# A change to a kernel

A Trainium2 kernel in Tile. Each change is traced through the code before it is run; then its result is given, and at the end why.

## The inputs

The reference program's inputs, by name, type and shape:

~~~text
L0_attn_a_x: float32 [4, 256, 256]
L0_attn_a_W_in: float32 [9248, 256]
L0_attn_a_conv_w: float32 [512, 1, 4]
L0_attn_a_conv_b: float32 [512]
L0_attn_a_A_log: float32 [32]
L0_attn_a_D_param: float32 [512]
L0_attn_a_dt_bias: float32 [32]
L0_attn_a_W_out: float32 [256, 512]
L0_attn_b_Wq: float32 [2048, 256]
L0_attn_b_Wk: float32 [2048, 256]
L0_attn_b_Wv: float32 [4096, 256]
L0_attn_b_Wo: float32 [256, 4096]
L0_attn_b_Wq_conv: float32 [2048, 128, 4]
L0_attn_b_bq_conv: float32 [2048]
L0_attn_b_Wk_conv: float32 [2048, 128, 4]
L0_attn_b_bk_conv: float32 [2048]
L0_attn_b_Wg: float32 [16, 256]
L0_attn_b_bg: float32 [16]
L0_attn_b_Wb: float32 [16, 256]
L0_attn_b_bb: float32 [16]
L0_ffn_gate_w: float32 [16, 256]
L0_ffn_sgate_w: float32 [1, 256]
L0_ffn_w13: float32 [16, 352, 256]
L0_ffn_w2: float32 [16, 256, 176]
L0_ffn_shared_gate_up_w: float32 [1408, 256]
L0_ffn_shared_down_w: float32 [256, 704]
~~~

## The kernel

This version passes the check below. Parts that the changes do not touch are left out, as marked.

~~~python
from contextlib import ExitStack
import concourse.bass as bass
import concourse.tile as tile
from concourse import mybir
from concourse._compat import with_exitstack
from concourse.ap import dram_disjoint_views
from concourse.masks import make_identity
F32 = mybir.dt.float32
FR = mybir.dt.float32r
BF = mybir.dt.bfloat16
I32 = mybir.dt.int32
AF = mybir.ActivationFunctionType
ALU = mybir.AluOpType
AX = mybir.AxisListType
P = 128
NB, SEQ, DM = 4, 256, 256
T = NB * SEQ
NT = T // P
KC = DM // P
MH, MHD, DI = 32, 16, 512
AH, VE = 16, 256
NE, TOPK, EI, SI = 16, 4, 176, 704
EH = EI // 2
NSH = (SI + P - 1) // P
SREST = SI % P
NSLOT = T * TOPK // P + NE - 1
SURE = T * TOPK // P + 4
NS2 = NSLOT + NSLOT % 2
MASKED = -1.0e30
@with_exitstack
def stack_kernel(
    ctx: ExitStack,
# ... lines 33 to 42 left out
    m_wout,
    a_wqk,
    a_wconv,
    a_bconv,
    a_wv,
# ... lines 48 to 55 left out
):
    nc = tc.nc
    const = ctx.enter_context(tc.tile_pool(name="const", bufs=1))
    resid = ctx.enter_context(tc.tile_pool(name="resid", bufs=1))
    small = ctx.enter_context(tc.tile_pool(name="small", bufs=1))
    wpool = ctx.enter_context(tc.tile_pool(name="wpool", bufs=3))
    dram = ctx.enter_context(tc.tile_pool(name="dram", bufs=1, space=bass.MemoryType.DRAM))
    psw = ctx.enter_context(tc.tile_pool(name="psw", bufs=4, space=bass.MemoryType.PSUM))
    psacc = ctx.enter_context(tc.tile_pool(name="psacc", bufs=1, space=bass.MemoryType.PSUM))
    def first(fn):
        def run(*args):
            with tc.high_priority(400):
                return fn(*args)
        return run
    def bank(name):
        return psw.tile([P, 512], F32, tag="bank", name=name)
    def acc_bank(j, name):
        return psacc.tile([P, 512], F32, tag=f"acc{j}", name=f"{name}_{j}")
    x = resid.tile([P, NT, DM], F32, tag="x", name="x")
    x_rows = x_in.rearrange("(t p) d -> p t d", p=P)
    for i in range(0, NT, 2):
        nc.sync.dma_start(x[:, i : i + 2, :], x_rows[:, i : i + 2, :])
    ident = const.tile([P, P], F32, tag="ident", name="ident")
    make_identity(nc, ident)
    upto = const.tile([P, P], F32, tag="upto", name="upto")
    nc.gpsimd.memset(upto, 1.0)
    nc.gpsimd.affine_select(
        out=upto, in_=upto, compare_op=ALU.is_ge, fill=0.0, base=0, pattern=[[1, P]], channel_multiplier=-1
    )
    after = const.tile([P, P], F32, tag="after", name="after")
    nc.gpsimd.memset(after, 1.0)
    nc.gpsimd.affine_select(
        out=after, in_=after, compare_op=ALU.is_gt, fill=0.0, base=0, pattern=[[-1, P]], channel_multiplier=1
    )
    fpool = rpool = None
    before = const.tile([P, P], BF, tag="before", name="before")
    nc.gpsimd.memset(before, 1.0)
    nc.gpsimd.affine_select(
        out=before, in_=before, compare_op=ALU.is_gt, fill=0.0, base=0, pattern=[[1, P]], channel_multiplier=-1
    )
    ones = const.tile([P, P], BF, tag="ones", name="ones")
    nc.gpsimd.memset(ones, 1.0)
    def counted(name, n, step, base, lane_step):
        ci = small.tile([P, n], I32, tag="counted", name=f"{name}_i", bufs=1)
        nc.gpsimd.iota(ci, pattern=[[step, n]], base=base, channel_multiplier=lane_step)
        c = const.tile([P, n], F32, tag=name, name=name)
        nc.vector.tensor_copy(c, ci)
        return c
    lane = counted("lane", P, 1, 0, 0)
    steps128 = counted("steps128", NT, P, 0, 0)
    pairno = counted("pairno", NT * TOPK, P, 1, 1)
    convw = const.tile([P, DI // P, 4], F32, tag="convw", name="convw")
    nc.gpsimd.dma_start(convw, m_convw)
    convb = const.tile([P, DI // P], F32, tag="convb", name="convb")
    nc.gpsimd.dma_start(convb, m_convb)
    dpar = const.tile([P, DI // P], F32, tag="dpar", name="dpar")
    nc.gpsimd.dma_start(dpar, m_d)
    dtb = const.tile([P, MH], F32, tag="dtb", name="dtb")
    nc.gpsimd.dma_start(dtb, m_dtb.partition_broadcast(P))
    alog = const.tile([P, MH], F32, tag="alog", name="alog")
    nc.gpsimd.dma_start(alog, m_alog.partition_broadcast(P))
    bbg = const.tile([P, 2 * AH], F32, tag="bbg", name="bbg")
    nc.gpsimd.dma_start(bbg, a_bbg.partition_broadcast(P))
    bconv = const.tile([P, 2, AH], F32, tag="bconv", name="bconv")
    nc.gpsimd.dma_start(bconv, a_bconv)
    def halves(hi, lo, src, hi_eng, lo_eng):
        (hi_eng.copy if hi_eng is nc.scalar else hi_eng.tensor_copy)(hi, src)
        lo_eng.tensor_sub(lo, src, hi)
    def pair(pool, shape, tag, name, bufs=None):
        kw = {} if bufs is None else {"bufs": bufs}
        return (
            pool.tile(shape, FR, tag=f"{tag}_h", name=f"{name}_h", **kw),
            pool.tile(shape, FR, tag=f"{tag}_l", name=f"{name}_l", **kw),
        )
    def load_split(shape, src, tag, name, hi_eng, lo_eng, bufs=3, sbufs=2, pool=wpool):
        st = pool.tile(shape, F32, tag=f"{tag}_s", name=f"{name}_s", bufs=sbufs)
        nc.sync.dma_start(st, src)
        w = pair(pool, shape, tag, name, bufs)
        halves(w[0], w[1], st, hi_eng, lo_eng)
        return w
    def mm3(ps, a, b, start, stop, **kw):
        nc.tensor.matmul(ps, a[0], b[0], start=start, stop=False, **kw)
        nc.tensor.matmul(ps, a[0], b[1], start=False, stop=False, **kw)
        nc.tensor.matmul(ps, a[1], b[0], start=False, stop=stop, **kw)
    def at(w, *idx):
        return (w[0][idx], w[1][idx])
    def small_w(src, n, name):
        return load_split([P, KC, n], src, f"sw{n}", name, nc.scalar, nc.vector, bufs=1, sbufs=1)
    class Normed:
        def __init__(self, tag, rows=None):
            self.tag, self.rows, self.T, self.tok = tag, rows, [None, None], [None] * NT
            self.mv = small.tile([P, NT, 2], F32, tag="ln_mv", name=f"mv_{tag}", bufs=2)
            self.rstd = small.tile([P, NT], F32, tag="ln_rstd", name=f"rstd_{tag}", bufs=2)
        @first
        def stats(self, half):
            tag, mv = self.tag, self.mv
            H = NT // 2
            s = slice(half * H, (half + 1) * H)
            for i in range(half * H, (half + 1) * H):
                st = small.tile([P, 6], F32, tag="ln_st", name=f"st_{tag}_{i}", bufs=3)
                nc.vector.bn_stats(st, x[:, i, :])
                nc.vector.bn_aggr(mv[:, i, :], st)
            ve = small.tile([P, H], F32, tag="ln_ve", name=f"ve_{tag}_{half}", bufs=2)
            nc.vector.tensor_scalar_add(ve, mv[:, s, 1], 1e-5)
            sd = small.tile([P, H], F32, tag="ln_sd", name=f"sd_{tag}_{half}", bufs=2)
            nc.scalar.activation(sd, ve, AF.Sqrt)
            r0 = small.tile([P, H], F32, tag="ln_r0", name=f"r0_{tag}_{half}", bufs=2)
            nc.vector.reciprocal(r0, sd)
            t = small.tile([P, H], F32, tag="ln_t", name=f"t_{tag}_{half}", bufs=2)
# ... lines 165 to 168 left out
            for i in range(half * H, (half + 1) * H):
                xn = small.tile([P, DM], F32, tag="xn", name=f"xn_{tag}_{i}", bufs=NT)
# ... lines 171 to 177 left out
        def turn(self, half):
            H = NT // 2
            xT = pair(resid, [P, KC, 512], f"xT{half}", f"xT_{self.tag}_{half}")
            for k in range(KC):
                pt = bank(f"pt_{self.tag}_{half}_{k}")
                for j in range(H):
                    nc.tensor.transpose(pt[:, bass.ts(j, P)], self.tok[half * H + j][:, k * P : (k + 1) * P], ident)
                halves(xT[0][:, k], xT[1][:, k], pt, nc.scalar, nc.vector)
            self.T[half] = xT
    def tokens_first(v, zT, first_row, n):
        rows = slice(first_row, first_row + n)
        for i in range(v.shape[1]):
            nc.tensor.transpose(v[:, i, :], zT[rows, bass.ts(i, P)], ident[rows, rows])
    def feature_proj(ps, xn, w, half):
        for k in range(KC):
            mm3(ps, w(k), at(xn.T[half], slice(None), k), k == 0, k == KC - 1)
    def narrow_proj(v, xn, w, n, half, name):
        ps = bank(name)
        feature_proj(ps, xn, lambda k: at(w, slice(None), k), half)
        zT = small.tile([n, 512], F32, tag="zT", name=f"{name}_s", bufs=1)
        nc.scalar.copy(zT, ps[:n, :])
        tokens_first(v[:, half * (NT // 2) : (half + 1) * (NT // 2), :], zT, 0, n)
    def log1p_exp_neg_abs(z, n, tag):
        def t(what):
            return small.tile([P, NT, n], F32, tag=f"l1p_{what}_{n}", name=f"{what}_{tag}")
# ... lines 203 to 213 left out
        nc.vector.tensor_mul(u, u, y)
        return u
    @first
    def tile_sums(g, nh, tag):
        res = []
        for what, tri in (("cum", upto), ("rest", after)):
            ps = bank(f"ps_{what}_{tag}")[:, : NT * nh].rearrange("p (t h) -> p t h", h=nh)
            nc.tensor.matmul(ps, tri, g, start=True, stop=True)
            s = small.tile([P, NT * MH], F32, tag=what, name=f"{what}_{tag}")
            s = s[:, : NT * nh].rearrange("p (t h) -> p t h", h=nh)
            nc.vector.tensor_copy(s, ps)
            res.append(s)
        return res
    @first
    def rows_to_dram(src, nh, dst, tag):
        flat = src.rearrange("p t h -> p (t h)")
        per = P // nh
        for g in range(NT * nh // P):
            ps = bank(f"ps_rt_{tag}_{g}")
            nc.tensor.transpose(ps[:, :P], flat[:, g * P : (g + 1) * P], ident)
            s = small.tile([P, P], F32, tag="rt", name=f"rt_{tag}_{g}", bufs=2)
            nc.vector.tensor_copy(s, ps[:, :P])
            for j in range(per):
                nc.sync.dma_start(dst[:, g * per + j, :], s[j * nh : (j + 1) * nh, :])
    def decays(dec, rows_d, cum, rest, h):
        rv = rows_d[h : h + 1].rearrange("h (b t) l -> h b t l", t=2)
        nc.sync.dma_start(dec[:, :, 0:2, :], rv.to_broadcast([P, NB, 2, P]))
        nc.sync.dma_start(dec[:, :, 2, :], rv[:, :, 1, :].to_broadcast([P, NB, P]))
        def cols(c, t):
            return c.rearrange("p (b t) h -> p b t h", t=2)[:, :, t, h : h + 1].to_broadcast([P, NB, P])
        for k, op, c, t in ((0, nc.vector.tensor_sub, cum, 0), (1, nc.vector.tensor_add, rest, 0), (2, nc.vector.tensor_sub, cum, 1)):
            op(dec[:, :, k, :], dec[:, :, k, :], cols(c, t))
        for k in (0, 2):
            diag = dec[:, :, k, :]
            nc.gpsimd.affine_select(
                out=diag,
                in_=diag,
                compare_op=ALU.is_ge,
                fill=MASKED,
                base=0,
                pattern=[[0, NB], [1, P]],
                channel_multiplier=-1,
            )
        nc.scalar.activation(dec, dec, AF.Exp)
    def scores(sc, dec, kT, qT, tag):
        for b in range(NB):
            ps = bank(f"sc_{tag}_{b}")
            first, second = bass.ds(b * SEQ, P), bass.ds(b * SEQ + P, P)
            nc.tensor.matmul(ps[:, :SEQ], kT[:, first], qT[:, bass.ts(b, SEQ)], start=True, stop=True)
            nc.tensor.matmul(ps[:, SEQ : SEQ + P], kT[:, second], qT[:, second], start=True, stop=True)
            nc.vector.tensor_mul(
                sc[:, b], ps[:, : SEQ + P].rearrange("p (k l) -> p k l", l=P), dec[:, b]
            )
    def add_transposed(acc, half, pool, tag):
        o = pool.tile([P, KC, 512], F32, tag="oT", name=f"oT_{tag}_{half}", bufs=1)
        for k in range(KC):
            (nc.scalar.copy if k else nc.vector.tensor_copy)(o[:, k], acc[k])
        for i2 in range(2):
            ps = bank(f"pt_{tag}_{half}_{i2}")
            i0 = half * 4 + i2 * 2
            for j in range(2):
                for k in range(KC):
                    nc.tensor.transpose(
                        ps[:, j * DM + k * P : j * DM + (k + 1) * P], o[:, k, bass.ts(2 * i2 + j, P)], ident
                    )
            nc.vector.tensor_add(x[:, i0 : i0 + 2, :], x[:, i0 : i0 + 2, :], ps.rearrange("p (t d) -> p t d", d=DM))
    def mixer_a(xn, nxt):
        NC4 = DI // P
        with ExitStack() as lctx:
            big = lctx.enter_context(tc.tile_pool(name="a_big", bufs=1))
            pro = tc.tile_pool(name="a_pro", bufs=2)
            work = pro.__enter__()
            valT = [big.tile([P, T], F32, tag=f"valT{c}", name=f"valT{c}") for c in range(NC4)]
            val = [big.tile([P, NT, 4, 48], F32, tag=f"val{c}", name=f"val{c}") for c in range(NC4)]
            gateT = [big.tile([P, T], F32, tag=f"gateT{c}", name=f"gateT{c}") for c in range(NC4)]
            for c in range(NC4):
                nc.gpsimd.memset(val[c][:, :, :, MHD : 2 * MHD], 0.0)
            wvg, vps = [None] * NC4, [None] * NC4
            def val_gate(c, half):
                if half == 0:
                    wvg[c] = load_split([P, 2, KC, P], m_wvg[c], "w512", f"wvg_{c}", nc.scalar, nc.vector)
                    vps[c] = work.tile([P, NB, SEQ + 3], F32, tag="vp", name=f"vp_{c}")
                    nc.gpsimd.memset(vps[c][:, :, 0:3], 0.0)
                w, vp = wvg[c], vps[c]
                ps = bank(f"ps_val_{c}_{half}")
                feature_proj(ps, xn, lambda k: at(w, slice(None), 0, k), half)
                nc.scalar.copy(vp[:, 2 * half : 2 * half + 2, 3:], ps.rearrange("p (b l) -> p b l", l=SEQ))
                ps = bank(f"ps_gate_{c}_{half}")
                feature_proj(ps, xn, lambda k: at(w, slice(None), 1, k), half)
                nc.scalar.activation(gateT[c][:, bass.ts(half, 512)], ps, AF.Silu)
            def convolve(c):
                vp = vps[c]
                acc = valT[c].rearrange("p (b l) -> p b l", l=SEQ)
                nc.vector.tensor_scalar(
                    acc, vp[:, :, 0:SEQ], convw[:, c, 0:1], convb[:, c : c + 1], ALU.mult, ALU.add
                )
                for j in range(1, 4):
                    nc.vector.scalar_tensor_tensor(
                        acc, vp[:, :, j : j + SEQ], convw[:, c, j : j + 1], acc, ALU.mult, ALU.add
                    )
                nc.scalar.activation(acc, acc, AF.Silu)
            def turn_values(c):
                for half in range(2):
                    pt = bank(f"pt_val_{c}_{half}")
                    for j in range(4):
                        nc.tensor.transpose(pt[:, bass.ts(j, P)], valT[c][:, bass.ts(4 * half + j, P)], ident)
                    pv = pt.rearrange("p (t g e d) -> p t g e d", t=4, e=2, d=MHD)
                    for e in range(2):
                        nc.vector.tensor_copy(
                            val[c][:, 4 * half : 4 * half + 4, :, 32 * e : 32 * e + MHD], pv[:, :, :, e, :]
                        )
            wdt = small_w(m_wdt, P, "wdt")
            zdt = acc_bank(0, "z_dt")[:, : NT * MH].rearrange("p (t n) -> p t n", n=MH)
            @first
            def log_decays():
                z = small.tile([P, NT, MH], F32, tag="z_dt", name="z_dt")
                nc.vector.tensor_add(z, zdt, dtb.unsqueeze(1).to_broadcast([P, NT, MH]))
                l1p = log1p_exp_neg_abs(z, MH, "dt")
                nc.vector.scalar_tensor_tensor(z, z, 0.0, l1p, ALU.max, ALU.add)
                ea = small.tile([P, MH], F32, tag="ea", name="ea")
                nc.scalar.activation(ea, alog, AF.Exp)
                nc.vector.scalar_tensor_tensor(
                    z, z, -1.0, ea.unsqueeze(1).to_broadcast([P, NT, MH]), ALU.mult, ALU.mult
                )
                return z
            xn.stats(0)
            xn.turn(0)
            xn.stats(1)
            val_gate(0, 0)
            narrow_proj(zdt, xn, wdt, MH, 0, "ps_dt_0")
            val_gate(1, 0)
            xn.turn(1)
            narrow_proj(zdt, xn, wdt, MH, 1, "ps_dt_1")
            z = log_decays()
# ... lines 348 to 354 left out
            cum_d = dram.tile([MH, NT, P], F32, tag="cum_a", name="cum_a")
# ... lines 356 to 363 left out
            work = lctx.enter_context(tc.tile_pool(name="a_work", bufs=2))
            def project(h):
                w = load_split([P, 2, KC, P], m_wbc[h], "w512", f"wbc_{h}", nc.scalar, nc.vector)
                dec = work.tile([P, NB, 3, P], F32, tag="dec", name=f"dec_{h}", bufs=5)
                decays(dec, cum_d, cum, rest, h)
                bc = []
                for s in range(2):
                    t = work.tile([P, T], F32, tag=f"bc{s}", name=f"bc{s}_{h}")
# ... lines 372 to 376 left out
                return h, dec, bc
            def score(h, dec, bc):
                scores(dec, dec, bc[0], bc[1], f"a{h}")
                return h, dec
# ... lines 381 to 397 left out
            def drain(pend):
                nonlocal group, yps
                group.append(score(*pend))
                if len(group) == 4:
# ... lines 402 to 406 left out
                    if p == 1:
                        for half in range(2):
                            cols = bass.ts(half, 512)
                            y = gateT[c][:, cols]
                            tmp = work.tile([P, 512], F32, tag="ytmp", name=f"ytmp_{c}_{half}", bufs=1)
# ... lines 412 to 453 left out
    def route(tag, lg):
        nk = NT * TOPK
        H = NT // 2
        r = {}
        def t(name, shape, dtype=F32):
            return rpool.tile(shape, dtype, tag=name, name=f"{name}_{tag}")
# ... lines 460 to 487 left out
        def ranks():
            ps = acc_bank(1, f"ps_rank_{tag}")
            pre = ps[:, : NT * NE].rearrange("p (t e) -> p t e", e=NE)
            tot = ps[:, NT * NE : NT * NE + NE]
            nc.tensor.matmul(pre, before, mb, start=True, stop=False, skip_group_check=True)
            for j in range(1, NT):
                nc.tensor.matmul(
                    pre[:, j:, :], ones, mb[:, : NT - j, :], start=False, stop=j == NT - 1, skip_group_check=True
                )
            for i in range(NT):
                nc.tensor.matmul(tot, ones, mb[:, i, :], start=False, stop=i == NT - 1, skip_group_check=True)
            r["pre"], r["tot"] = pre, tot
        @first
        def numbered():
            a, b = cnt
            nc.vector.tensor_single_scalar(a[:, :, NE:], rep[:, :, :NE], 0.0, ALU.is_lt)
            m = t("mask", [P, NT, NE])
            nc.vector.tensor_copy(m, a[:, :, NE:])
            for sh in (1, 2, 4, 8):
                nc.vector.tensor_add(b[:, :, NE:], a[:, :, NE:], a[:, :, NE - sh : 2 * NE - sh])
                a, b = b, a
            nc.vector.tensor_mul(m, m, a[:, :, NE:])
            r["cnt"] = m
# ... lines 511 to 548 left out
        def inverse(q):
            oh = rpool.tile([P, NT, P], FR, tag="oh", name=f"oh_{tag}_{q}", bufs=2)
            js = bass.ts(q, NT)
            def spread(what, n):
                return what[:, js].unsqueeze(2).to_broadcast([P, NT, n])
# ... lines 554 to 556 left out
            os = rpool.tile([P, NT, NS2], FR, tag="os", name=f"os_{tag}_{q}", bufs=2)
# ... lines 558 to 563 left out
        def inverse_sum(q):
            if q == 0:
                r["tab"] = acc_bank(2, f"ps_tab_{tag}")[:, :NS2]
            oh, os = r["inv", q]
            for j in range(NT):
                nc.tensor.matmul(
                    r["tab"], oh[:, j], os[:, j], start=q + j == 0, stop=q == TOPK - 1 and j == NT - 1
                )
        @first
        def inverse_table():
            tab = r["tab"]
            ti = fpool.tile([P, NS2], I32, tag="ti", name=f"ti_{tag}")
            nc.vector.tensor_single_scalar(ti, tab, -1.0, ALU.add)
            gi = fpool.tile([P, NS2], I32, tag="gi", name=f"gi_{tag}")
            nc.vector.tensor_single_scalar(gi, ti, T - 1, ALU.bitwise_and)
            wi = fpool.tile([P, NS2], I32, tag="wi", name=f"wi_{tag}")
            nc.vector.tensor_single_scalar(wi, ti, 2 * TOPK * T - 1, ALU.bitwise_and)
            r["gather"], r["scatter"] = gi, wi
        def owners():
# ... lines 583 to 591 left out
            ei = fpool.tile([1, NSLOT], I32, tag="ei", name=f"ei_{tag}")
            nc.vector.tensor_single_scalar(ei, ef, float(NE - 1), ALU.min)
            used = fpool.tile([1, 1], I32, tag="used", name=f"used_{tag}")
            nc.vector.tensor_copy(used, r["end"][0:1, NE - 1 : NE])
            r["owner"], r["used"] = ei, used
        def picked():
            pick = t("pick", [P, TOPK, NT, NE])
            for k in range(TOPK):
                nc.vector.scalar_tensor_tensor(
                    pick[:, k], r["cnt"], float(k + 1), wts[:, :, :NE], ALU.is_equal, ALU.mult
                )
            ck = fpool.tile([P, TOPK, NT], F32, tag="ck", name=f"ck_{tag}")
            nc.vector.tensor_reduce(ck, pick, AX.X, ALU.add)
            r["ck"] = ck
        return r, weights, ranks, numbered, bases, inverse, inverse_sum, inverse_table, owners, picked
    def ffn(tag, xn, nxt):
        nonlocal fpool, rpool
        with ExitStack() as fctx:
            fpool = fctx.enter_context(tc.tile_pool(name=f"f_{tag}", bufs=1))
            w13 = fpool.tile([P, NE, KC, 2 * EI], F32, tag="w13", name=f"w13_{tag}")
            w2e = fpool.tile([EH, NE, 2, DM], F32, tag="w2e", name=f"w2e_{tag}")
            sdn = fpool.tile([P, NSH, DM], F32, tag="sdn", name=f"sdn_{tag}")
            hT = [fpool.tile([P, T], F32, tag=f"hT{c}", name=f"hT_{tag}_{c}") for c in range(NSH)]
            sg = fpool.tile([P, NT], F32, tag="sg", name=f"sg_{tag}")
            with ExitStack() as lctx:
                rpool = lctx.enter_context(tc.tile_pool(name=f"r_{tag}", bufs=1))
                lg = acc_bank(0, f"ps_router_{tag}")[:, : NT * (NE + 1)].rearrange("p (t n) -> p t n", n=NE + 1)
                r, weights, ranks, numbered, bases, inverse, inverse_sum, inverse_table, owners, picked = route(tag, lg)
                wsh = [None] * NSH
                def fetch(c):
                    wsh[c] = load_split([P, 2, KC, P], f_sgu[c], "w512", f"sgu_{tag}_{c}", nc.scalar, nc.gpsimd)
                def up(c, half):
                    w = wsh[c]
                    pg, pu = bank(f"pg_{tag}_{c}_{half}"), bank(f"pu_{tag}_{c}_{half}")
                    feature_proj(pg, xn, lambda k: at(w, slice(None), 0, k), half)
                    feature_proj(pu, xn, lambda k: at(w, slice(None), 1, k), half)
                    if c == 0:
                        route_rows(half, pg)
                    nr = SREST if c == 0 else P
                    s = rpool.tile([P, 512], F32, tag="silu", name=f"silu_{tag}_{c}_{half}", bufs=2)
                    nc.scalar.activation(s[:nr], pg[:nr], AF.Silu)
                    nc.vector.tensor_mul(hT[c][:nr, bass.ts(half, 512)], s[:nr], pu[:nr])
                @first
                def route_rows(half, pg):
                    rows = slice(SREST, SREST + NE + 1)
                    lT = rpool.tile([P, 512], F32, tag="lT", name=f"lT_{tag}_{half}", bufs=1)
                    nc.scalar.copy(lT[rows], pg[rows])
                    tokens_first(lg[:, half * (NT // 2) : (half + 1) * (NT // 2), :], lT, SREST, NE + 1)
# ... lines 640 to 678 left out
            with ExitStack() as lctx:
                work = lctx.enter_context(tc.tile_pool(name=f"s_{tag}", bufs=3))
                yk = nc.dram_tensor(f"yk_{tag}", [TOPK * T, DM], F32, kind="Internal").ap()
                yks = dram_disjoint_views(yk, NSLOT)
                def ring(n, shape, name, pool=work, dtype=F32):
                    return [pool.tile(shape, dtype, tag=f"{name}{i}", name=f"{name}{i}_{tag}", bufs=1) for i in range(n)]
                AHEAD = 6
# ... lines 686 to 695 left out
                def gather(s):
                    xg = xgs[s % AHEAD]
                    nc.gpsimd.indirect_dma_start(
                        out=xg,
                        out_offset=None,
                        in_=xn.rows[:, :],
                        in_offset=bass.IndirectOffsetOnAxis(ap=r["gather"][:, s : s + 1], axis=0),
                        bounds_check=T - 1,
                        oob_is_err=False,
                    )
                def turn(s):
                    ps, xg, xs = px[s % 2], xgs[s % AHEAD], xss[s % 3]
                    for k in range(KC):
                        nc.tensor.transpose(ps[:, bass.ts(k, P)], xg[:, bass.ts(k, P)], ident)
                    halves(xs[0], xs[1], ps[:, :DM].rearrange("p (k t) -> p k t", t=P), nc.scalar, nc.vector)
                def expert(s):
                    e = nc.values_load(
                        r["owner"][0:1, s : s + 1],
                        engines=[mybir.EngineType.PE, mybir.EngineType.Activation, mybir.EngineType.DVE],
                        min_val=0,
                        max_val=NE - 1,
                        skip_runtime_bounds_check_because="counts at most 16 experts, and takes the least of that and 15",
                    )
                    st["e", s] = e
                    halves(wss[s % 2][0], wss[s % 2][1], w13[:, e], nc.scalar, nc.vector)
                def gate_up(s):
                    gu, xs, g, h = pgu[s % 2][:, : 2 * EI], xss[s % 3], gs[s % 2], hs[s % 2]
                    for k in range(KC):
                        mm3(gu, at(xs, slice(None), k), at(wss[s % 2], slice(None), k), k == 0, k == KC - 1)
                    nc.scalar.activation(g, gu[:, :EI], AF.Silu)
                    nc.vector.tensor_mul(h, g, gu[:, EI:])
                def turn_back(s):
                    ps, h, ht = ph[s % 2], hs[s % 2], hss[s % 3]
                    for j in range(2):
                        nc.tensor.transpose(ps[:EH, bass.ts(j, P)], h[:, bass.ts(j, EH)], ident)
                    nc.vector.tensor_copy(ht, ps[:EH, :DM].rearrange("p (j t) -> p j t", t=P))
                def down_out(s):
                    y, ht, ys = py[s % 2][:, :DM], hss[s % 3], yss[s % 3]
                    for j in range(2):
                        nc.tensor.matmul(y, ht[:, j], w2e[:, st["e", s], j, :], start=j == 0, stop=j == 1)
                    nc.scalar.copy(ys, y)
                    nc.gpsimd.indirect_dma_start(
                        out=yks[s][:, :],
                        out_offset=bass.IndirectOffsetOnAxis(ap=r["scatter"][:, s : s + 1], axis=0),
                        in_=ys,
                        in_offset=None,
                        bounds_check=TOPK * T - 1,
                        oob_is_err=False,
                    )
                for s in range(AHEAD):
# ... lines 746 to 752 left out
                with ExitStack() as arms:
                    for s in range(-2, NSLOT + 2):
                        if s - 2 >= SURE and (s - 2 - SURE) % 2 == 0:
                            arms.enter_context(tc.If(used > s - 2))
                        if 0 <= s + 1 < NSLOT:
# ... lines 758 to 768 left out
            with ExitStack() as lctx:
                work = lctx.enter_context(tc.tile_pool(name=f"c_{tag}", bufs=3))
                yv = yk.rearrange("(k t p) d -> p t k d", k=TOPK, p=P)
                for i in range(NT):
                    yt = work.tile([P, TOPK, DM], F32, tag="yt", name=f"yt_{tag}_{i}", bufs=3)
                    nc.sync.dma_start(yt, yv[:, i])
                    acc = acc_bank(i % 4, f"ps_sdn_{tag}_{i}")[:, :DM]
                    for c in range(NSH):
                        nr = SREST if c == 0 else P
                        nc.tensor.matmul(
                            acc, hT[c][:nr, bass.ts(i, P)], sdn[:nr, c], start=c == 0, stop=c == NSH - 1,
                        )
                    nc.vector.scalar_tensor_tensor(
# ... lines 782 to 787 left out
                    if nxt is None:
                        nc.sync.dma_start(out[i * P : (i + 1) * P, :], x[:, i, :])
                    elif i == NT // 2 - 1:
                        nxt.stats(0)
# ... lines 792 to 794 left out
    def mixer_b(xn, nxt):
        with ExitStack() as lctx:
            big = lctx.enter_context(tc.tile_pool(name="b_big", bufs=1))
            work = lctx.enter_context(tc.tile_pool(name="b_work", bufs=2))
            xt = pair(big, [P, NT, DM], "xt", "xt_b")
            wbg = small_w(a_wbg, P, "wbg")
            zbg = bank("z_bg")[:, : NT * 2 * AH].rearrange("p (t n) -> p t n", n=2 * AH)
            raws = []
            for s in range(2):
                r = pair(big, [P, NB, SEQ + 3], f"raw{s}", f"raw{s}")
                for t in r:
                    nc.gpsimd.memset(t[:, :, 0:3].bitcast(F32), 0.0)
                raws.append(r)
            acc = [[acc_bank(2 * half + k, "acc_b") for k in range(KC)] for half in range(2)]
            ALLP = slice(None)
            cum = rest = rows_d = None
            @first
            def log_gates():
                zb = small.tile([P, NT, 2 * AH], F32, tag="z_dt", name="z_b")
                nc.vector.tensor_add(zb, zbg, bbg.unsqueeze(1).to_broadcast([P, NT, 2 * AH]))
                l1p = log1p_exp_neg_abs(zb, 2 * AH, "beta")
                nc.vector.scalar_tensor_tensor(zb, zb, 0.0, l1p, ALU.min, ALU.subtract)
                return zb
            @first
            def gate_rows(zb):
                cum, rest = tile_sums(zb[:, :, :AH], AH, "b")
                gated = small.tile([P, NT, AH], F32, tag="gated", name="gated")
                nc.vector.tensor_add(gated, cum, zb[:, :, AH:])
                rows_d = dram.tile([AH, NT, P], F32, tag="rows_b", name="rows_b")
                return cum, rest, gated, rows_d
            def fetch(h):
                w = load_split([P, 2, KC, P], a_wqk[h], "w512", f"wqk_{h}", nc.scalar, nc.vector)
                wcv = [
                    load_split(
                        [P, 4, P], a_wconv[h, s], "wcv", f"wcv_{h}_{s}", nc.scalar, nc.vector,
                        bufs=2, sbufs=2, pool=work,
                    )
                    for s in range(2)
                ]
                return w, wcv
            def decay(h):
                dec[h] = work.tile([P, NB, 3, P], F32, tag="dec", name=f"dec_b{h}", bufs=3)
                decays(dec[h], rows_d, cum, rest, h)
            def proj(h, w, half):
                for s in range(2):
                    raw = raws[s]
                    ps = bank(f"ps_qk_{h}_{s}_{half}")
                    feature_proj(ps, xn, lambda k: at(w, ALLP, s, k), half)
                    pv = ps.rearrange("p (b l) -> p b l", l=SEQ)
                    b2 = slice(2 * half, 2 * half + 2)
                    halves(raw[0][:, b2, 3:], raw[1][:, b2, 3:], pv, nc.scalar, nc.vector)
            def conv(h, wcv):
                qk[h] = []
                for s in range(2):
                    raw = raws[s]
                    r = work.tile([P, T], F32, tag=f"qk{s}", name=f"qk_{h}_{s}")
                    for half in range(2):
                        ps = bank(f"ps_cv_{h}_{s}_{half}")
                        b2 = slice(2 * half, 2 * half + 2)
                        for j in range(4):
                            mm3(ps, at(wcv[s], ALLP, j), at(raw, ALLP, b2, slice(j, j + SEQ)), j == 0, j == 3)
                        nc.scalar.activation(r[:, bass.ts(half, 512)], ps, AF.Silu, bias=bconv[:, s, h : h + 1])
                    qk[h].append(r)
            def value_out(h):
                wv = load_split([P, 2, DM], a_wv[h], "w512", f"wv_{h}", nc.scalar, nc.vector)
                wo = load_split([P, 2, DM], a_wo[h], "w512", f"wo_{h}", nc.scalar, nc.vector)
                ps = bank(f"ps_m_{h}")
                for f in range(KC):
                    for v in range(2):
                        mm3(ps[:, bass.ts(f, DM)], at(wv, ALLP, v, bass.ts(f, P)), at(wo, ALLP, v), v == 0, v == 1)
                m[h] = pair(work, [P, KC, DM], "m", f"m_{h}", 4)
                halves(m[h][0], m[h][1], ps.rearrange("p (f d) -> p f d", d=DM), nc.scalar, nc.vector)
            def mixed(g, half, between=lambda: None):
                S, ms = st["S"], [m.pop(2 * g) if half else m[2 * g], m.pop(2 * g + 1) if half else m[2 * g + 1]]
                o = pair(work, [P, KC, 2, 512], "o", f"o_{g}_{half}", 1)
                for bb in range(2):
                    b = 2 * half + bb
                    for f in range(KC):
                        ps = bank(f"ps_o_{g}_{b}_{f}")
                        pv = ps.rearrange("p (h l) -> p h l", h=2)
                        cf = bass.ts(f, P)
                        mm3(
                            pv.rearrange("p h (t l) -> p h t l", l=P),
                            at(xt, ALLP, 2 * b, cf), at(S, ALLP, ALLP, b, slice(0, 2)), True, False,
                            skip_group_check=True,
                        )
                        mm3(
                            pv[:, :, P:],
                            at(xt, ALLP, 2 * b + 1, cf), at(S, ALLP, ALLP, b, 2), False, True,
                            skip_group_check=True,
                        )
                        c2 = bass.ts(bb, SEQ)
                        halves(o[0][:, f, :, c2], o[1][:, f, :, c2], pv, nc.scalar, nc.vector)
                between()
                for hh in range(2):
                    for k in range(KC):
                        for f in range(KC):
                            mm3(
                                acc[half][k],
                                at(ms[hh], ALLP, f, bass.ts(k, P)),
                                at(o, ALLP, f, hh),
                                g == 0 and hh == 0 and f == 0,
                                g == AH // 2 - 1 and hh == 1 and f == 1,
                            )
            st, m, dec, qk = {}, {}, {}, {}
            def score(h):
                if h % 2 == 0:
                    st["S"] = pair(work, [P, 2, NB, 3, P], "S", f"S_{h}", 1)
                d = dec.pop(h)
                scores(d, d, qk[h][1], qk.pop(h)[0], f"b{h}")
                for b in range(NB):
                    halves(st["S"][0][:, h % 2, b], st["S"][1][:, h % 2, b], d[:, b], nc.scalar, nc.gpsimd)
            w0, wcv0 = fetch(0)
            for i in range(NT // 2):
                halves(xt[0][:, i], xt[1][:, i], xn.tok[i], nc.scalar, nc.gpsimd)
            narrow_proj(zbg, xn, wbg, 2 * AH, 0, "ps_bg_0")
            proj(0, w0, 0)
            value_out(0)
            value_out(1)
            xn.turn(1)
            narrow_proj(zbg, xn, wbg, 2 * AH, 1, "ps_bg_1")
            proj(0, w0, 1)
            zb = log_gates()
            for i in range(NT // 2, NT):
                halves(xt[0][:, i], xt[1][:, i], xn.tok[i], nc.scalar, nc.gpsimd)
            conv(0, wcv0)
            cum, rest, gated, rows_d = gate_rows(zb)
            rows_to_dram(gated, AH, rows_d, "b")
            decay(0)
            decay(1)
            for h in range(1, AH):
                w, wcv = fetch(h)
                proj(h, w, 0)
                proj(h, w, 1)
                if h > 1:
                    score(h - 1)
                if h % 2 == 0:
                    decay(h)
                    decay(h + 1)
                conv(h, wcv)
                if h == 1:
                    score(0)
                if h % 2 == 0:
                    for half in range(2):
                        mixed(h // 2 - 1, half, lambda: value_out(h + half))
            score(AH - 1)
            mixed(AH // 2 - 1, 0)
            add_transposed(acc[0], 0, work, "b")
            nxt.stats(0)
            mixed(AH // 2 - 1, 1)
            nxt.turn(0)
            add_transposed(acc[1], 1, work, "b")
            nxt.stats(1)
    def ffn_rows(tag):
        return dram.tile([T, DM], F32, tag=f"xn_{tag}", name=f"xn_d_{tag}")
# ... lines 950 to 954 left out
def _laid_out(i):
    import numpy as np
    def k_major(w):
        return w.reshape(w.shape[0], KC, P).transpose(2, 1, 0)
    def padded(w, n):
        return np.concatenate([w, np.zeros((n - w.shape[0],) + w.shape[1:], w.dtype)])
    def chunks(*ws):
        return np.stack([w.reshape(-1, P, KC, P).transpose(0, 3, 2, 1) for w in ws], axis=2)
    a = {n[len("L0_attn_a_") :]: np.asarray(v) for n, v in i.items() if n.startswith("L0_attn_a_")}
    b = {n[len("L0_attn_b_") :]: np.asarray(v) for n, v in i.items() if n.startswith("L0_attn_b_")}
    f = {n[len("L0_ffn_") :]: np.asarray(v) for n, v in i.items() if n.startswith("L0_ffn_")}
    w_in = a["W_in"]
    conv = [b[n].reshape(AH, P, P, 4).transpose(0, 2, 3, 1) for n in ("Wq_conv", "Wk_conv")]
    sgu = f["shared_gate_up_w"]
    def shared(w, *more):
        return np.concatenate([padded(np.concatenate([w[SI - SREST :], *more]), P), w[: SI - SREST]])
    bc = w_in[2 * DI : 2 * DI + 2 * MH * P].reshape(2, MH * P, DM)
    arrays = {
# ... lines 973 to 981 left out
        "m_wout": a["W_out"].T.reshape(DI // P, P, DM),
        "a_wqk": chunks(b["Wq"], b["Wk"]),
        "a_wconv": np.stack(conv, axis=1),
        "a_bconv": np.stack([b[n].reshape(AH, P).T for n in ("bq_conv", "bk_conv")], axis=1),
        "a_wv": b["Wv"].reshape(AH, 2, P, DM).transpose(0, 2, 1, 3),
        "a_wbg": k_major(padded(np.concatenate([b["Wb"], b["Wg"]]), P)),
        "a_bbg": np.concatenate([b["bb"], b["bg"]]),
        "a_wo": b["Wo"].T.reshape(AH, 2, P, DM).transpose(0, 2, 1, 3),
        "f_w13": f["w13"].reshape(NE, 2 * EI, KC, P).transpose(0, 3, 2, 1),
        "f_w2": f["w2"].reshape(NE, DM, 2, EH).transpose(0, 3, 2, 1),
        "f_sgu": chunks(shared(sgu[:SI], f["gate_w"], f["sgate_w"]), shared(sgu[SI:])),
        "f_sdown": shared(f["shared_down_w"].T).reshape(NSH, P, DM).transpose(1, 0, 2),
    }
    return {n: np.ascontiguousarray(v) for n, v in arrays.items()}
def kernel(**inputs):
    import concourse.bacc as _bacc
    import concourse.tile as _tile
    from concourse import mybir as _mybir
    from concourse.bass_utils import run_bass_kernel_spmd as _run
    nc = _bacc.Bacc("TRN2", target_bir_lowering=False, num_devices=1)
    arrays, args = {}, []
    for name, v in _laid_out(inputs).items():
        arrays[f"in_{name}_dram"] = v
        args.append(nc.dram_tensor(f"in_{name}_dram", v.shape, _mybir.dt.from_np(v.dtype), kind="ExternalInput").ap())
    args.append(nc.dram_tensor("out_0_dram", (T, DM), F32, kind="ExternalOutput").ap())
    with _tile.TileContext(nc) as tc:
        stack_kernel(tc, *args)
    r = _run(nc, [arrays], core_ids=[0])
    return r.results[0]["out_0_dram"].reshape(NB, SEQ, DM)
~~~

## The check

Each version is built for the chip and then run in the instruction-level simulator with its race detector on. The run must end, and the outputs must be finite and agree with the reference within bounds. A version can fail by a data race, a semaphore race, a deadlock, NaN or inf, wrong values, a read of memory that it has not written, or a refusal by the build. The simulator fills memory that was never written with NaN and refuses most reads of bytes that still belong to an earlier tile. Tile gives a tile its slot at its first write; tiles of one tag take their slots in the order in which the code first writes them, while other ready work may be reordered; a deadlock over slots is found when the kernel is built.

## Change 1, to the kernel above

~~~diff
--- before.py
+++ after.py
@@ -26,6 +26,7 @@
 NSLOT = T * TOPK // P + NE - 1
 SURE = T * TOPK // P + 4
 NS2 = NSLOT + NSLOT % 2
+HS = SEQ // 2
 MASKED = -1.0e30
 @with_exitstack
 def stack_kernel(
@@ -255,8 +256,8 @@
                 channel_multiplier=-1,
             )
         nc.scalar.activation(dec, dec, AF.Exp)
-    def scores(sc, dec, kT, qT, tag):
-        for b in range(NB):
+    def scores(sc, dec, kT, qT, tag, bs=range(NB)):
+        for b in bs:
             ps = bank(f"sc_{tag}_{b}")
             first, second = bass.ds(b * SEQ, P), bass.ds(b * SEQ + P, P)
             nc.tensor.matmul(ps[:, :SEQ], kT[:, first], qT[:, bass.ts(b, SEQ)], start=True, stop=True)
@@ -265,7 +266,7 @@
                 sc[:, b], ps[:, : SEQ + P].rearrange("p (k l) -> p k l", l=P), dec[:, b]
             )
     def add_transposed(acc, half, pool, tag):
-        o = pool.tile([P, KC, 512], F32, tag="oT", name=f"oT_{tag}_{half}", bufs=1)
+        o = pool.tile([P, T], F32, tag="qk1", name=f"oT_{tag}_{half}", bufs=1).rearrange("p (k t) -> p k t", k=KC)
         for k in range(KC):
             (nc.scalar.copy if k else nc.vector.tensor_copy)(o[:, k], acc[k])
         for i2 in range(2):
@@ -799,12 +800,15 @@
             xt = pair(big, [P, NT, DM], "xt", "xt_b")
             wbg = small_w(a_wbg, P, "wbg")
             zbg = bank("z_bg")[:, : NT * 2 * AH].rearrange("p (t n) -> p t n", n=2 * AH)
-            raws = []
-            for s in range(2):
-                r = pair(big, [P, NB, SEQ + 3], f"raw{s}", f"raw{s}")
-                for t in r:
-                    nc.gpsimd.memset(t[:, :, 0:3].bitcast(F32), 0.0)
-                raws.append(r)
+            even = pair(big, [P, NB, HS + 2], "even", "even")
+            diff = pair(big, [P, 2, NB, HS + 2], "diff", "diff")
+            odd = [big.tile([P, 2, HS + 1], F32, tag=f"odd{half}", name=f"odd{half}") for half in range(2)]
+            for t in odd:
+                nc.gpsimd.memset(t[:, :, 0:1], 0.0)
+            for t in even:
+                nc.gpsimd.memset(t[:, :, 0:1].bitcast(F32), 0.0)
+            for t in diff:
+                nc.gpsimd.memset(t[:, :, :, 0:1].bitcast(F32), 0.0)
             acc = [[acc_bank(2 * half + k, "acc_b") for k in range(KC)] for half in range(2)]
             ALLP = slice(None)
             cum = rest = rows_d = None
@@ -823,38 +827,46 @@
                 rows_d = dram.tile([AH, NT, P], F32, tag="rows_b", name="rows_b")
                 return cum, rest, gated, rows_d
             def fetch(h):
-                w = load_split([P, 2, KC, P], a_wqk[h], "w512", f"wqk_{h}", nc.scalar, nc.vector)
-                wcv = [
-                    load_split(
-                        [P, 4, P], a_wconv[h, s], "wcv", f"wcv_{h}_{s}", nc.scalar, nc.vector,
-                        bufs=2, sbufs=2, pool=work,
-                    )
-                    for s in range(2)
-                ]
-                return w, wcv
+                return load_split([P, 2, KC, P], a_wqk[h], "w512", f"wqk_{h}", nc.scalar, nc.vector)
+            def fetch_conv(h, s):
+                st = work.tile([P, 6, P], F32, tag="wcv_s", name=f"wcv_{h}_{s}_s", bufs=2)
+                nc.sync.dma_start(st[:, 0:4], a_wconv[h, s])
+                nc.gpsimd.tensor_add(st[:, 4:6], st[:, 0:4:2], st[:, 1:4:2])
+                w = pair(work, [P, 6, P], "wcv", f"wcv_{h}_{s}", 2)
+                halves(w[0], w[1], st, nc.scalar, nc.vector)
+                return w
             def decay(h):
                 dec[h] = work.tile([P, NB, 3, P], F32, tag="dec", name=f"dec_b{h}", bufs=3)
                 decays(dec[h], rows_d, cum, rest, h)
-            def proj(h, w, half):
-                for s in range(2):
-                    raw = raws[s]
-                    ps = bank(f"ps_qk_{h}_{s}_{half}")
-                    feature_proj(ps, xn, lambda k: at(w, ALLP, s, k), half)
-                    pv = ps.rearrange("p (b l) -> p b l", l=SEQ)
-                    b2 = slice(2 * half, 2 * half + 2)
-                    halves(raw[0][:, b2, 3:], raw[1][:, b2, 3:], pv, nc.scalar, nc.vector)
-            def conv(h, wcv):
-                qk[h] = []
-                for s in range(2):
-                    raw = raws[s]
-                    r = work.tile([P, T], F32, tag=f"qk{s}", name=f"qk_{h}_{s}")
-                    for half in range(2):
-                        ps = bank(f"ps_cv_{h}_{s}_{half}")
-                        b2 = slice(2 * half, 2 * half + 2)
-                        for j in range(4):
-                            mm3(ps, at(wcv[s], ALLP, j), at(raw, ALLP, b2, slice(j, j + SEQ)), j == 0, j == 3)
-                        nc.scalar.activation(r[:, bass.ts(half, 512)], ps, AF.Silu, bias=bconv[:, s, h : h + 1])
-                    qk[h].append(r)
+            def proj(h, w, s, half):
+                ps = bank(f"ps_qk_{h}_{s}_{half}")
+                feature_proj(ps, xn, lambda k: at(w, ALLP, s, k), half)
+                pv = ps.rearrange("p (b i e) -> p b i e", e=2, b=2)
+                re, ro = pv[:, :, :, 0], pv[:, :, :, 1]
+                b2, body = slice(2 * half, 2 * half + 2), slice(1, HS + 1)
+                d = work.tile([P, 2, 2, HS], F32, tag="d", name=f"d_{h}_{s}_{half}", bufs=2)
+                halves(even[0][:, b2, body], even[1][:, b2, body], re, nc.scalar, nc.vector)
+                nc.scalar.copy(odd[half][:, :, body], ro)
+                nc.vector.tensor_sub(d[:, 0], odd[half][:, :, :HS], re)
+                nc.vector.tensor_sub(d[:, 1], re, odd[half][:, :, body])
+                halves(diff[0][:, :, b2, body], diff[1][:, :, b2, body], d, nc.scalar, nc.vector)
+            def conv(h, s, w):
+                ps = [bank(f"ps_cv_{h}_{s}_{i}") for i in range(3)]
+                for i, (r, js) in enumerate(
+                    ((even, (4, 5)), (at(diff, ALLP, 0), (0, 2)), (at(diff, ALLP, 1), (1, 3)))
+                ):
+                    for j in range(2):
+                        mm3(ps[i], at(w, ALLP, js[j]), at(r, ALLP, ALLP, slice(j, j + HS)), j == 0, j == 1)
+                both = work.tile([P, 512], F32, tag="both", name=f"both_{h}_{s}", bufs=1)
+                nc.scalar.copy(both, ps[0])
+                t = work.tile([P, T], F32, tag=f"qk{s}", name=f"qk_{h}_{s}", bufs=2 - s)
+                tv = t.rearrange("p (i e) -> p i e", e=2)
+                nc.vector.tensor_add(tv[:, :, 0], ps[1], both)
+                nc.vector.tensor_sub(tv[:, :, 1], both, ps[2])
+                for half in range(2):
+                    c = bass.ts(half, 512)
+                    nc.scalar.activation(t[:, c], t[:, c], AF.Silu, bias=bconv[:, s, h : h + 1])
+                qk[h, s] = t
             def value_out(h):
                 wv = load_split([P, 2, DM], a_wv[h], "w512", f"wv_{h}", nc.scalar, nc.vector)
                 wo = load_split([P, 2, DM], a_wo[h], "w512", f"wo_{h}", nc.scalar, nc.vector)
@@ -897,46 +909,60 @@
                                 g == AH // 2 - 1 and hh == 1 and f == 1,
                             )
             st, m, dec, qk = {}, {}, {}, {}
-            def score(h):
-                if h % 2 == 0:
+            def score(h, bs=range(NB)):
+                if h % 2 == 0 and 0 in bs:
                     st["S"] = pair(work, [P, 2, NB, 3, P], "S", f"S_{h}", 1)
-                d = dec.pop(h)
-                scores(d, d, qk[h][1], qk.pop(h)[0], f"b{h}")
-                for b in range(NB):
+                d = dec[h]
+                scores(d, d, qk[h, 1], qk[h, 0], f"b{h}", bs)
+                for b in bs:
                     halves(st["S"][0][:, h % 2, b], st["S"][1][:, h % 2, b], d[:, b], nc.scalar, nc.gpsimd)
-            w0, wcv0 = fetch(0)
+            w = fetch(0)
             for i in range(NT // 2):
                 halves(xt[0][:, i], xt[1][:, i], xn.tok[i], nc.scalar, nc.gpsimd)
             narrow_proj(zbg, xn, wbg, 2 * AH, 0, "ps_bg_0")
-            proj(0, w0, 0)
+            proj(0, w, 0, 0)
             value_out(0)
             value_out(1)
             xn.turn(1)
             narrow_proj(zbg, xn, wbg, 2 * AH, 1, "ps_bg_1")
-            proj(0, w0, 1)
+            proj(0, w, 0, 1)
+            wcv = [fetch_conv(0, 0), None]
             zb = log_gates()
             for i in range(NT // 2, NT):
                 halves(xt[0][:, i], xt[1][:, i], xn.tok[i], nc.scalar, nc.gpsimd)
-            conv(0, wcv0)
+            wcv[1] = fetch_conv(0, 1)
             cum, rest, gated, rows_d = gate_rows(zb)
+            conv(0, 0, wcv[0])
             rows_to_dram(gated, AH, rows_d, "b")
+            proj(0, w, 1, 0)
+            proj(0, w, 1, 1)
             decay(0)
             decay(1)
+            w = fetch(1)
+            wcv[0] = fetch_conv(1, 0)
+            conv(0, 1, wcv[1])
             for h in range(1, AH):
-                w, wcv = fetch(h)
-                proj(h, w, 0)
-                proj(h, w, 1)
-                if h > 1:
+                g = h // 2 - 1
+                proj(h, w, 0, 0)
+                proj(h, w, 0, 1)
+                wcv[1] = fetch_conv(h, 1)
+                if h % 2 == 0:
                     score(h - 1)
-                if h % 2 == 0:
                     decay(h)
                     decay(h + 1)
-                conv(h, wcv)
-                if h == 1:
-                    score(0)
-                if h % 2 == 0:
-                    for half in range(2):
-                        mixed(h // 2 - 1, half, lambda: value_out(h + half))
+                else:
+                    score(h - 1, range(NB // 2))
+                conv(h, 0, wcv[0])
+                proj(h, w, 1, 0)
+                proj(h, w, 1, 1)
+                if h + 1 < AH:
+                    w = fetch(h + 1)
+                    wcv[0] = fetch_conv(h + 1, 0)
+                if g >= 0:
+                    mixed(g, h % 2, lambda: value_out(h))
+                if h % 2:
+                    score(h - 1, range(NB // 2, NB))
+                conv(h, 1, wcv[1])
             score(AH - 1)
             mixed(AH // 2 - 1, 0)
             add_transposed(acc[0], 0, work, "b")
~~~

### Trace

1. Hunks in order.
- `HS = 128`.
- `scores` gains `bs`.
- `add_transposed`: `o` moves from tag `oT` to tag `qk1`, `[P, T]`, `bufs=1`, viewed `[P, KC, 512]`.
- `raws` replaced by `even` (FR pair, `[P,4,130]`), `diff` (FR pair, `[P,2,4,130]`), `odd` (two F32 `[P,2,129]`), column 0 zeroed.
- `fetch` drops the conv weights; `fetch_conv` builds six taps; `proj` and `conv` take one `s`; new tags `d`, `both`; `qk1` has `bufs=1`.
- `score` takes `bs`; the schedule is reordered; `mixed` runs one half per `h`.

2. Algebra. The old output is `y[l] = sum_j W_j x[l+j-3]`. With `e_i = x[2i]`, `o_i = x[2i+1]`:
`y[2i] = W0 o_{i-2} + W1 e_{i-1} + W2 o_{i-1} + W3 e_i`, and `y[2i+1] = W0 e_{i-1} + W1 o_{i-1} + W2 e_i + W3 o_i`.
`st[:, 4:6] = st[:, 0:4:2] + st[:, 1:4:2]` gives tap 4 = W0+W1, tap 5 = W2+W3. Column c of `even` holds `e_{c-1}`, so `ps[0] = (W0+W1)e_{i-1} + (W2+W3)e_i`.
`odd` column c holds `o_{c-1}`, so `d[:,0]_i = o_{i-1} - e_i` and `d[:,1]_i = e_i - o_i`.
`ps[1] = W0(o_{i-2}-e_{i-1}) + W2(o_{i-1}-e_i)`; adding `both` gives `y[2i]`.
`ps[2] = W1(e_{i-1}-o_{i-1}) + W3(e_i-o_i)`; `both - ps[2]` gives `y[2i+1]`.
At i=0 column 0 is zero in `even` and `diff`, and `d[:,0]_0 = -e_0`: `y[0] = -W2 e_0 + (W2+W3)e_0 = W3 e_0`. The identity holds at the edge.

3. Layout. `ps` in `proj` is two sequences of 256, split `(b i e)` with b=2, i=128, e=2. In `conv`, 4 × 128 = 512 columns fill one bank; `t` viewed `(i e)` has index `(b*128+i)*2+e = b*256+2i+e`, the token order.

4. Unwritten bytes. `even` and `diff` have 130 columns; the memsets write column 0, `body` writes 1..128, and `slice(j, j+HS)` reads 0..127 and 1..128. Column 129 is never read. Both halves of `proj` precede each `conv`: for h=0, `proj(0,w,0,0)`, `proj(0,w,0,1)`, `conv(0,0)`, then `proj(0,w,1,*)`, `conv(0,1)`. `st` is complete after the DMA (0:4) and the GpSimd add (4:6).

5. Reuse of `even`/`diff` across `s`. Order in a trip: `proj s0`, `conv s0`, `proj s1`, `conv s1`; each conv reads before the next proj overwrites, all on tracked tiles. `wcv[0]` is rebound to head h+1 only after `conv(h,0)`; `w` after `proj(h,w,1,1)`; `wcv[1]` holds `(h,1)` at `conv(h,1)`.

6. Operands. Each `tensor_sub`/`tensor_add` has one PSUM input at most (`re`, `ps[1]`, `ps[2]`), which meets the one-input rule for VectorE in the Trainium skill, "PSUM — Partial Sum Buffer". GpSimd touches only SBUF. ScalarE and VectorE both read the `proj` bank; Tile serialises same-bank pairs. All SBUF inputs start at partition 0. The FR operands are written by `halves` into FR tiles; offsets j=1 are 4-byte aligned. Whether the build restricts float32r access patterns further, the Trainium skill does not say; this stays a build risk.

7. `mixed` coverage. h=1: g=-1, skipped. h=2: `mixed(0,0)`; h=3: `mixed(0,1)`; h=14, 15: g=6. The tail does g=7. Each `acc[half]` sees g=0..7 in order, `start` at g=0, `stop` at g=7.

8. Is `st["S"]` right when read? h=1: `score(0,[0,1])` allocates `S_0`, `score(0,[2,3])` completes head 0. h=2: `score(1)` fills index 1, `mixed(0,0)` reads `S_0`. h=3: `score(2,[0,1])` rebinds `st["S"]` to a new tile `S_2`, with `bufs` 1, and writes `[:,0,0..1]`. Then `mixed(0,1)` executes `S = st["S"]`, which is now `S_2`, and reads b=2,3 for both heads.
In `S_2`, `[:,0,2..3]` is written by `score(2,[2,3])`, later in the same trip, and `[:,1,2..3]` by `score(3)` at h=4. At `mixed(0,1)` neither is written under that name.

9. Check of step 8 against the condition `if h % 2 == 0 and 0 in bs`. At h=3 the call is `score(2, range(2))`: 2 is even and 0 is in `range(0,2)`, so the allocation fires. With one slot, `S_2` takes the bytes of `S_0`, released after `mixed(0,0)`, its last traced reader. Those bytes at b=2,3 still hold heads 0 and 1, the values intended, so the arithmetic would be right on the chip, but the bytes belong to the earlier tile `S_0`. The read `at(S, ALLP, ALLP, b, slice(0, 2))` with b=2 has no writer in `S_2` before it, and the later write by `score(2,[2,3])` follows it in program order as a write after read. The simulator refuses this read, on every schedule.

10. Slots, since a build deadlock would come earlier.
- `qk1` (1): `qk[h,1]` is written in `conv(h,1)`; all readers of `qk[h-1,1]` (`score(h-1)`, both parts for odd h) come before. `oT` follows `score(15)`, and the second `oT` follows the transposes of the first.
- `qk0` (2): `qk[h,0]` needs `qk[h-2,0]` free; scored by trip h-1.
- `dec` (3): at h=2, `dec_0`, `dec_1` are finished before `decay(2)`, `decay(3)`.
- `m` (4): `m_2` at h=2, `m_3` at h=3; `mixed(0,1)` frees 0 and 1 before `m_4` at h=4. In `mixed(0,1)`, `m_0..m_3` are live: four.
- `wcv` (2): at h, `(h,0)` and `(h,1)` live; `(h+1,0)` follows `conv(h,0)`.
- `w512` (3): `w(h+1)`, `wv`, `wo` live together: three, with `w(h)` finished.
- `bank` (4): `zbg` is held until `log_gates`; before it, other banks turn over singly. `conv(0,0)` takes three after `log_gates`.
No cycle appears.

11. Space per partition in `mixer_b`. Old: `raws` 4×4144 = 16576, `wcv` 6×2048 = 12288, `qk` 16384, `oT` 4096: 49344. New: `even` 4160, `diff` 8320, `odd` 2064, `wcv` 6×3072 = 18432, `d` 4096, `both` 2048, `qk` 12288: 51408. Growth is about 2 KiB; the total cannot be formed. `mixer_a` may also call `add_transposed` in lines left out (`project_out`); there `work` holds no printed `qk1` tag, so the size equals the old `oT`, 4096 bytes.

12. Weighing. Algebra, layout and slot counts close. Possible earlier stops are a build refusal for space or a float32r pattern, neither shown by the printed lines. The certain fault is at h=3: `mixed(0,1)` reads `S_2[:, :, 2:4]`, bytes still owned by `S_0`. The version is expected to build and then stop at that read.

Verdict before the run: it reads memory that it has not written, or goes out of bounds (chance of passing: 7 in 100).

### Result

The version read memory that it had not written, or went out of bounds.

~~~text
RuntimeError: Attempt to read data for sbuf tensor S_2_h_6354 (id: 620) accessed memory that's potentially conflicting with
  - S_0_h_5915 (line 128, id: 572)
~~~

## Trying a fix

Step 8 found it: the message's `S_2_h` is the tile that `mixed(0, 1)` reads at trip 3, and `S_0_h` the earlier owner of those bytes. A repair must give each pair of sequences its own tile, so `S_0`'s second half outlives the first; the space stays equal.

~~~diff
--- before.py
+++ after.py
@@ -878,5 +878,5 @@
                 halves(m[h][0], m[h][1], ps.rearrange("p (f d) -> p f d", d=DM), nc.scalar, nc.vector)
             def mixed(g, half, between=lambda: None):
-                S, ms = st["S"], [m.pop(2 * g) if half else m[2 * g], m.pop(2 * g + 1) if half else m[2 * g + 1]]
+                S, ms = st["S", half], [m.pop(2 * g) if half else m[2 * g], m.pop(2 * g + 1) if half else m[2 * g + 1]]
                 o = pair(work, [P, KC, 2, 512], "o", f"o_{g}_{half}", 1)
                 for bb in range(2):
@@ -888,10 +888,10 @@
                         mm3(
                             pv.rearrange("p h (t l) -> p h t l", l=P),
-                            at(xt, ALLP, 2 * b, cf), at(S, ALLP, ALLP, b, slice(0, 2)), True, False,
+                            at(xt, ALLP, 2 * b, cf), at(S, ALLP, ALLP, bb, slice(0, 2)), True, False,
                             skip_group_check=True,
                         )
                         mm3(
                             pv[:, :, P:],
-                            at(xt, ALLP, 2 * b + 1, cf), at(S, ALLP, ALLP, b, 2), False, True,
+                            at(xt, ALLP, 2 * b + 1, cf), at(S, ALLP, ALLP, bb, 2), False, True,
                             skip_group_check=True,
                         )
@@ -911,10 +911,12 @@
             st, m, dec, qk = {}, {}, {}, {}
             def score(h, bs=range(NB)):
-                if h % 2 == 0 and 0 in bs:
-                    st["S"] = pair(work, [P, 2, NB, 3, P], "S", f"S_{h}", 1)
+                for b in bs:
+                    if h % 2 == 0 and b % 2 == 0:
+                        st["S", b // 2] = pair(work, [P, 2, NB // 2, 3, P], f"S{b // 2}", f"S{b // 2}_{h}", 1)
                 d = dec[h]
                 scores(d, d, qk[h, 1], qk[h, 0], f"b{h}", bs)
                 for b in bs:
-                    halves(st["S"][0][:, h % 2, b], st["S"][1][:, h % 2, b], d[:, b], nc.scalar, nc.gpsimd)
+                    S = st["S", b // 2]
+                    halves(S[0][:, h % 2, b % 2], S[1][:, h % 2, b % 2], d[:, b], nc.scalar, nc.gpsimd)
             w = fetch(0)
             for i in range(NT // 2):
~~~

At trip 3 `score(2, range(2))` now replaces only the first half's tile, last read by `mixed(0, 0)`; `mixed(0, 1)` reads the second half, filled by `score(0)` and `score(1)`, before `score(2, range(2, 4))` replaces it. The tail reads both after `score(15)`. Each member takes 6144 bytes in place of half of 12288, so the total is unchanged. The remaining risk is a later fault that the stop hid, such as wrong values from the rewritten convolution, whose algebra closes. Chance of passing: 88 in 100.

The patched version passed the check.

The run confirms the second-half tiles and, in the simulator, the rewritten convolution; the patched version was not run on a chip. The patch cures the fault and gives up nothing of the change: `score` and `mixed` keep their halves and places. Another place would be the trip order, with `mixed(g, 1)` ahead of `score(h - 1, range(NB // 2))`, but that gives up having those first-half scores before `mixed`. So a tile for each pair of sequences is one repair, and not, as the text before the patch has it, what a repair must give.

## Why change 1 failed

The rule is the simulator's, reported in the message: it refuses most reads of bytes that still belong to an earlier tile, and this matmul operand's read is one of them. Before the change, both halves of `mixed` ran at h=2, before `score(2)` at h=3 rebound `st["S"]`.

In program order the stale bytes hold the intended scores. A chip would read them rightly only if the read were ordered after the writes to `S_0`, and the read has no writer of its bytes in `S_2` to wait for; this was not run.

The trace in hindsight. Steps 8 and 9 decided it, and the run bore them out. The totals of step 11 recount to 49344 and 51408. The first run reached the simulator, which settles the doubts about space, float32r access patterns and slot deadlock. The patched version keeps the even/odd convolution and passed, which supports step 2 in the simulator. Step 9's claim that the arithmetic is right on the chip assumes an ordering that no printed line gives; not run. Step 11's remark on `mixer_a` calling `add_transposed` rested on left-out lines.

To carry over. When a change splits a producer or consumer into halves across loop trips, check at each read which tile a rebound variable names. A reader that comes after the rebinding reads the new tile, not the one that holds its data: where the new tile's own writes have not yet covered what it reads, with one slot it meets the earlier tile's bytes, and with more it still reads bytes that nothing has written under the new name.
